# A change to a kernel

A Trainium2 kernel in raw Bass. Each change is traced through the code before it is run; then its result is given, and at the end why.

## The inputs

From the reference program:

~~~python
kernel_name = 'mk_adj_preln_d2_adj_r2_6ce142'
_drawn_inputs = setup_inputs
def setup_inputs(seed: int=0):
    np.random.seed(seed)
    _w = jnp.asarray
    def _rec_inputs():
        import jax
        import jax.numpy as jnp
        _gk = jax.random.key(seed)
        x = -0.0002928 + 1 * jax.random.normal(jax.random.fold_in(_gk, 1), (4096, 256), jnp.float32)
        _w = (1.0 + jnp.arange(4096, dtype=jnp.float32)) ** (-0.5)
        _w = _w / _w.mean()
        _pij = jnp.clip(0.000488281 * _w[:, None] * _w[None, :], 0.0, 1.0)
        _a = jax.random.uniform(jax.random.fold_in(_gk, 2), (4096, 4096)) < _pij
        _af = _a.astype(jnp.float32)
        adj = _af
        return (x, adj)
    x, adj = _rec_inputs()
    def _L0_gnn_setup():
        import jax, jax.numpy as jnp
        import numpy as np
        N = 4096
        D_IN = 256
        HEADS = 8
        DPH = 256 // HEADS
        EDGE_P = 0.01
        key = jax.random.key(seed)
        k1, k2, k3 = jax.random.split(key, 3)
        H = jax.random.normal(k1, (N, D_IN), dtype=jnp.float32)
        adj = (jax.random.uniform(k2, (N, N)) < EDGE_P).astype(jnp.float32)
        limit = float(np.sqrt(6.0 / (D_IN + DPH)))
        W = jax.random.uniform(k3, (HEADS, D_IN, DPH), jnp.float32, -limit, limit)
        b = jnp.zeros((HEADS, DPH), jnp.float32)
        return {'H': H, 'adj': adj, 'W': W, 'b': b}
    _L0_gnn_all = _L0_gnn_setup()
    _L0_gnn_in = {k: v for k, v in _L0_gnn_all.items() if k in ('W', 'b')}
    del _L0_gnn_all
    def _L1_gnn_setup():
        import jax, jax.numpy as jnp
        import numpy as np
        N = 4096
        DIN = 256
        DOUT = 256
        key = jax.random.key(seed)
        k1, k2, k3 = jax.random.split(key, 3)
        H_in = jax.random.normal(k1, (N, DIN), dtype=jnp.float32)
        u = jax.random.uniform(k2, (N, N), dtype=jnp.float32)
        upper = (u < 0.005).astype(jnp.float32)
        upper = jnp.triu(upper, k=1)
        A = upper + upper.T
        limit = np.sqrt(6.0 / (DIN + DOUT)).astype(np.float32)
        W = jax.random.uniform(k3, (DIN, DOUT), dtype=jnp.float32, minval=-limit, maxval=limit)
        return {'H_in': H_in, 'A': A, 'W': W}
    _L1_gnn_all = _L1_gnn_setup()
    _L1_gnn_in = {k: v for k, v in _L1_gnn_all.items() if k in ('W',)}
    del _L1_gnn_all
    return {'x': x, 'adj': adj, 'L0_gnn_W': _L0_gnn_in['W'], 'L0_gnn_b': _L0_gnn_in['b'], 'L1_gnn_W': _L1_gnn_in['W']}
def setup_inputs(seed=0):
    import zlib
    import numpy as np
    out = dict(_drawn_inputs(seed))
    spreads = {'L0_gnn_b': (0.0, 0.1)}
    factors = {}
    for name, (base, spread) in spreads.items():
        noise = np.random.default_rng([zlib.crc32(name.encode()), seed]).standard_normal(out[name].shape)
        drawn = base * np.exp(spread * noise) if base else spread * noise
        out[name] = jnp.asarray(drawn.astype(out[name].dtype))
    for name, factor in factors.items():
        out[name] = (out[name] * factor).astype(out[name].dtype)
    return out
~~~

## The kernel

This version passes the check below. Lines that stand in the diff are not repeated here, as marked.

~~~python
from contextlib import ExitStack
import concourse.bass as bass
from concourse import mybir
from concourse.alu_op_type import AluOpType as ALU
DT = mybir.dt
ACT = mybir.ActivationFunctionType
P = 128
N = 4096
D = 256
BLOCKS = N // P
CHUNK = 512
CHUNKS = N // CHUNK
BATCH = CHUNK // P
GROUP_BLOCKS = 2
GROUP = GROUP_BLOCKS * CHUNK
GROUPS = BLOCKS // GROUP_BLOCKS
STAGES = 4
RING = 8
KEPT_FIRST, KEPT_LAST = 1, CHUNKS - 2
KEPT = KEPT_LAST - KEPT_FIRST + 1
ALL0 = CHUNKS * GROUPS
CHECKS0 = KEPT * GROUPS
H_SCALE = 2.0 ** 11
A_UNIT = 2.0 ** -14
S_UNSCALE = 1.0 / (H_SCALE * A_UNIT)
# ... lines 26 to 36 stand in the diff
        self.engine, self.sem, self.base, self.count = engine, sem, 0, 0
    def step(self, instruction):
        instruction.then_inc(self.sem, 1)
        self.count += 1
    def settle(self):
        self.engine.wait_ge(self.sem, self.base + self.count)
    def link(self, instruction):
        self.step(instruction)
        self.settle()
def build(nc, x_in, adj_in, w0_in, w1_in, b_in, out):
    with ExitStack() as ctx:
        def sb(name, shape, dt):
            return ctx.enter_context(nc.sbuf_tensor(name, shape, dt))
        def sem(name):
            return ctx.enter_context(nc.semaphore(name))
        kept = sb("kept", [P, KEPT * GROUPS * GROUP], DT.float8e5)
        ring = sb("ring", [P, RING * GROUP], DT.float8e5)
        stage = sb("stage", [P, STAGES, GROUP], DT.float32)
        hsplit = sb("hsplit", [P, BLOCKS, 2, D], DT.float16)
        xs = sb("xs", [P, BLOCKS, D], DT.float32)
        w = sb("w", [P, 2, D], DT.float32)
        st = sb("st", [P, 2, CHUNK], DT.float32)
        bias = sb("bias", [P, D], DT.float32)
# ... lines 60 to 67 stand in the diff
        bn = sb("bn", [P, BATCH, 6], DT.float32)
        mean_twice = sb("mean_twice", [P, 2, BATCH], DT.float32)
        mean_diff = sb("mean_diff", [P, BATCH], DT.float32)
        m2_sum = sb("m2_sum", [P, BATCH], DT.float32)
        radicand = sb("radicand", [P, 2, CHUNKS, 2 * BATCH], DT.float32)
        root = sb("root", [P, 2, CHUNKS, 2 * BATCH], DT.float32)
        inv = sb("inv", [P, 2, CHUNKS, 2 * BATCH], DT.float32)
        newton = sb("newton", [P, 2 * BATCH], DT.float32)
# ... lines 76 to 83 stand in the diff
        ring16 = ring[:].bitcast(DT.uint16)
        ring32 = ring[:].bitcast(DT.uint32)
        eye32 = eye8[:].bitcast(DT.uint32)
        x_loaded = [sem(f"x_loaded{b}") for b in range(CHUNKS)]
        staged = [sem(f"staged{s}") for s in range(STAGES)]
        w_loaded = sem("w_loaded")
        bias_loaded = sem("bias_loaded")
        cast_done = sem("cast_done")
        check_done = sem("check_done")
        deg_added = sem("deg_added")
        edge_sums = sem("edge_sums")
        pe_groups = sem("pe_groups")
        s_evacuated = sem("s_evacuated")
        w_product = sem("w_product")
        w_read = sem("w_read")
        degrees_read = sem("degrees_read")
        radicand_ready = sem("radicand_ready")
        root_ready = sem("root_ready")
        norm_ready = sem("norm_ready")
        h_ready = sem("h_ready")
        split_ready = sem("split_ready")
        biased = sem("biased")
        consts = sem("consts")
        diag_added = sem("diag_added")
        out_ready = sem("out_ready")
        stored = sem("stored")
        dve_step = sem("dve_step")
        block = ctx.enter_context(nc.Block())
        def tile8(c, g):
            if KEPT_FIRST <= c <= KEPT_LAST:
                o = ((c - KEPT_FIRST) * GROUPS + g) * GROUP
                return kept[:, o:o + GROUP]
            s = g % RING
# ... lines 117 to 124 stand in the diff
                    sp.nop(nofuse=True)
                    sp.wait_ge(check_done, checks)
                src = adj_in[c, :, g * GROUP:(g + 1) * GROUP] if isinstance(c, int) else \
                    adj_in[bass.ds(c, 1), :, g * GROUP:(g + 1) * GROUP].rearrange("a p f -> (a p) f")
                sp.dma_start(stage[:, s, :], src).then_inc(staged[s], 16)
            def load_x(b):
# ... lines 131 to 204 stand in the diff
            act.activation(eye8[:], eye[:], ACT.Copy, scale=A_UNIT, saturate=False).then_inc(diag_added, 1)
            def cast(layer, c, g):
                n = load_index(layer, c, g)
                act.wait_ge(staged[n % STAGES], 16 * (n // STAGES + 1))
                if not KEPT_FIRST <= c <= KEPT_LAST:
                    u = ring_use(layer, c, g) - RING
# ... lines 211 to 218 stand in the diff
                k = 4 if layer == 0 else 8
                act.wait_ge(radicand_ready, layer * CHUNKS + b + 1)
                nc.scalar.activation(root[:, layer, b, 0:k], radicand[:, layer, b, 0:k], ACT.Sqrt
                                     ).then_inc(root_ready, 1)
            def normalise(layer, b):
                act.wait_ge(norm_ready, layer * CHUNKS + b + 1)
                if layer * CHUNKS + b >= 2:
                    act.wait_ge(split_ready, layer * CHUNKS + b - 1)
                for j in range(BATCH):
                    m = b * BATCH + j
                    last = nc.scalar.activation(hfull[:, b % 2, j, :], xs[:, m, :], ACT.Relu,
                                                bias=norm_bias[:, layer, m:m + 1], scale=norm_scale[:, layer, m:m + 1])
# ... lines 231 to 250 stand in the diff
                        evacuate(0, c - 1)
                    if g == 13:
                        square_roots(1, c - 1)
            for g in range(GROUPS):
                cast(0, CHUNKS - 1, g)
                if g == 7:
                    evacuate(0, CHUNKS - 2)
                if g == 9:
# ... lines 259 to 272 stand in the diff
            for c in range(CHUNKS - 1):
                evacuate(1, c)
            for g in range(RING, GROUPS):
                cast(1, CHUNKS - 1, g)
            evacuate(1, CHUNKS - 1)
        @block.vector
        def _(dve):
            chain = Chain(dve, dve_step)
            def statistics(layer, b):
                turn = b % 2 if layer == 0 else 0
                if layer == 0 and b > 0:
                    dve.wait_ge(radicand_ready, b)
                if layer == 0 and b > 1:
                    dve.wait_ge(norm_ready, b - 1)
                for j in range(BATCH):
                    chain.step(nc.vector.bn_stats(bn[:, j, :], block_of(xs, b * BATCH + j)))
                mean_even, m2_even, mean_odd, m2_odd = (bn[:, :, i] for i in (1, 2, 4, 5))
                chain.settle()
                chain.step(nc.vector.tensor_tensor(mean_twice[:, turn], mean_even, mean_odd, ALU.add))
                chain.step(nc.vector.tensor_tensor(mean_diff[:], mean_even, mean_odd, ALU.subtract))
                chain.step(nc.vector.tensor_tensor(m2_sum[:], m2_even, m2_odd, ALU.add))
                chain.settle()
                chain.step(nc.vector.scalar_tensor_tensor(out=mean_diff[:], in0=mean_diff[:], scalar=0.25,
                                                          in1=mean_diff[:], op0=ALU.mult, op1=ALU.mult))
                chain.step(nc.vector.tensor_scalar(m2_sum[:], m2_sum[:], 1.0 / D, EPS, ALU.mult, ALU.add))
                chain.settle()
                nc.vector.tensor_tensor(part_of(radicand, layer, b, 0, BATCH), m2_sum[:], mean_diff[:], ALU.add
                                        ).then_inc(radicand_ready, 1)
            def block_of(t, m):
                return t[:, m, :] if isinstance(m, int) else t[:, bass.ds(m, 1), :].rearrange("p a d -> p (a d)")
            def part_of(t, layer, b, lo, hi):
                v = t[:, layer]
                return v[:, b, lo:hi] if isinstance(b, int) else \
                    v[:, bass.ds(b, 1), lo:hi].rearrange("p a d -> p (a d)")
# ... lines 307 to 331 stand in the diff
                    dve.wait_ge(pe_groups, (CHUNKS - 1) * GROUPS + 2 * b + 2)
# ... lines 333 to 340 stand in the diff
                column = bad[:, index:index + 1] if isinstance(index, int) else bad[:, bass.ds(index, 1)]
# ... lines 342 to 349 stand in the diff
                elif KEPT_FIRST <= c <= KEPT_LAST:
# ... lines 351 to 423 stand in the diff
                    epilogue0(CHUNKS - 2)
                if g == 9:
# ... lines 426 to 442 stand in the diff
            epilogue1(0)
            with dve.Fori(1, CHUNKS - 2) as c:
                epilogue1(c)
            for g in range(8, 12):
                check1(CHUNKS - 1, g)
            epilogue1(CHUNKS - 2)
            for g in range(12, GROUPS):
                check1(CHUNKS - 1, g)
            epilogue1(CHUNKS - 1)
        @block.gpsimd
        def _(pool):
            pool.memset(eye[:], 0.0).then_inc(consts, 1)
            pool.wait_ge(consts, 1)
            pool.affine_select(out=eye[:], in_=eye[:], compare_op=ALU.not_equal, fill=1.0, base=0,
                               pattern=[[-1, P]], channel_multiplier=1).then_inc(consts, 1)
            pool.memset(per_edge[:], 1.0 / BYTE_UNIT).then_inc(consts, 1)
            pool.wait_ge(bias_loaded, 16)
            for b in range(CHUNKS):
                rows = xs[:, b * BATCH:(b + 1) * BATCH, :]
                pool.wait_ge(h_ready, b + 1)
                pool.tensor_tensor(rows, rows, bias[:].unsqueeze(1).to_broadcast([P, BATCH, D]), ALU.add
                                   ).then_inc(biased, 1)
            diagonals = BATCH
            step = (CHUNK + P) // 4
            def add_eye(words, base):
                for j in range(diagonals):
                    o = base + j * step
                    d = words[:, o:o + P // 4] if isinstance(o, int) else words[:, bass.ds(o, P // 4)]
                    last = nc.gpsimd.tensor_tensor(d, d, eye32, ALU.add)
                last.then_inc(diag_added, 1)
            pool.wait_ge(diag_added, 1)
            pool.wait_ge(cast_done, ALL0 + 2)
            add_eye(ring32, 0)
            with pool.Fori(KEPT_FIRST, KEPT_LAST + 1) as c:
                tile_words = GROUP // 4
                add_eye(kept32, (c - KEPT_FIRST) * (GROUPS * tile_words) + c * (2 * tile_words))
            for b in range(CHUNKS - 1):
                pool.wait_ge(out_ready, b + 1)
                pool.dma_start(out[:, b * BATCH * D:(b + 1) * BATCH * D],
                               xs[:, b * BATCH:(b + 1) * BATCH, :].rearrange("p j d -> p (j d)")).then_inc(stored, 16)
            pool.wait_ge(cast_done, ALL0 + 2 * GROUPS)
            add_eye(ring32, (GROUPS - 2) % RING * (GROUP // 4))
            b = CHUNKS - 1
            pool.wait_ge(out_ready, b + 1)
            pool.dma_start(out[:, b * BATCH * D:(b + 1) * BATCH * D],
                           xs[:, b * BATCH:(b + 1) * BATCH, :].rearrange("p j d -> p (j d)")).then_inc(stored, 16)
            pool.wait_ge(stored, 16 * CHUNKS)
def kernel(x, adj, L0_gnn_W, L0_gnn_b, L1_gnn_W):
    import numpy as np
    import concourse.bacc as bacc
    from concourse.bass_utils import run_bass_kernel_spmd
    x, adj, w0, b0, w1 = (np.asarray(a) for a in (x, adj, L0_gnn_W, L0_gnn_b, L1_gnn_W))
    arrays = {
        "x_in": np.ascontiguousarray(x.reshape(BLOCKS, P, D).transpose(1, 0, 2)).reshape(P, BLOCKS * D),
        "adj_in": np.ascontiguousarray(adj.reshape(CHUNKS, CHUNK, BLOCKS, P).transpose(0, 3, 2, 1)
                                       ).reshape(CHUNKS, P, BLOCKS * CHUNK),
        "w0_in": np.ascontiguousarray(w0.transpose(1, 0, 2)).reshape(D, D),
        "w1_in": np.ascontiguousarray(w1),
        "b_in": np.ascontiguousarray(b0).reshape(D),
    }
    nc = bacc.Bacc("TRN2", target_bir_lowering=False, num_devices=1)
    ins = [nc.dram_tensor(k, v.shape, DT.float32, kind="ExternalInput").ap() for k, v in arrays.items()]
    out = nc.dram_tensor("out", (P, BLOCKS * D), DT.float32, kind="ExternalOutput").ap()
    build(nc, *ins, out)
    r = run_bass_kernel_spmd(nc, [arrays], core_ids=[0])
    return np.ascontiguousarray(r.results[0]["out"].reshape(P, BLOCKS, D).transpose(1, 0, 2)).reshape(N, D)
~~~

## The check

Each version is built for the chip and then run in the instruction-level simulator with its race detector on. The run must end, and the outputs must be finite and agree with the reference within bounds. A version can fail by a data race, a semaphore race, a deadlock, NaN or inf, wrong values, a read of memory that it has not written, or a refusal by the build. The simulator fills memory that was never written with NaN and refuses most reads of bytes that still belong to an earlier tile.

## Change 1, to the kernel above

~~~diff
--- before.py
+++ after.py
@@ -26,11 +26,13 @@
 EPS = 1e-5
 BYTE_UNIT = 4.0
 STEPS0 = (BATCH + 5) + 6 + 1
+def position(c, g):
+    return 2 * g + c if isinstance(c, int) and c < 2 else c * GROUPS + g
 def ring_use(layer, c, g):
     return (2 * layer + (c != 0)) * GROUPS + g
 def load_index(layer, c, g):
     if layer == 0:
-        return c * GROUPS + g
+        return position(c, g)
     return ALL0 + (c != 0) * GROUPS + g
 class Chain:
     def __init__(self, engine, sem):
@@ -60,8 +62,8 @@
         hfull = sb("hfull", [P, 2, BATCH, D], DT.float32)
         bad_out = sb("bad_out", [P, GROUP], DT.uint8)
         bad = sb("bad", [P, ALL0], DT.float32)
-        byte_sum = sb("byte_sum", [P, GROUP // 2], DT.uint16)
-        edge_sum = sb("edge_sum", [P, CHUNK], DT.bfloat16)
+        byte_sum = sb("byte_sum", [P, 2, GROUP // 2], DT.uint16)
+        edge_sum = sb("edge_sum", [P, 2, CHUNK], DT.bfloat16)
         per_edge = sb("per_edge", [P, 1], DT.bfloat16)
         eye = sb("eye", [P, P], DT.float32)
         eye8 = sb("eye8", [P, P], DT.float8e5)
@@ -76,8 +78,8 @@
         norm_scale = sb("norm_scale", [P, 2, BLOCKS], DT.float32)
         norm_bias = sb("norm_bias", [P, 2, BLOCKS], DT.float32)
         ps_s = [[ctx.enter_context(nc.psum_tensor(f"ps_s{a}{q}", [P, CHUNK], DT.float32)) for q in range(2)]
-                for a in range(2)]
-        ps_w = [ctx.enter_context(nc.psum_tensor(f"ps_w{j}", [P, CHUNK], DT.float32)) for j in range(BATCH)]
+                for a in range(3)]
+        ps_w = [ctx.enter_context(nc.psum_tensor(f"ps_w{j}", [P, CHUNK], DT.float32)) for j in range(2)]
         ps_deg = ps_w[0][:, D:D + BATCH]
         kept16 = kept[:].bitcast(DT.uint16)
         kept32 = kept[:].bitcast(DT.uint32)
@@ -117,8 +119,8 @@
             return ring[:, s * GROUP:(s + 1) * GROUP]
         @block.sync
         def _(sp):
-            def load(c, g, casts, checks=None):
-                s = g % STAGES
+            def load(c, g, n, casts, checks=None):
+                s = n % STAGES
                 if casts is not None:
                     sp.wait_ge(cast_done, casts)
                 if checks is not None:
@@ -131,74 +133,98 @@
                 sp.dma_start(xs[:, b * BATCH:(b + 1) * BATCH, :],
                              x_in[:, b * BATCH * D:(b + 1) * BATCH * D].rearrange("p (j d) -> p j d", d=D)
                              ).then_inc(x_loaded[b], 16)
+            def load_w(w_in):
+                sp.dma_start(w[:], w_in.rearrange("(q p) e -> p q e", p=P)).then_inc(w_loaded, 16)
+            def free_of(n):
+                before = n - STAGES
+                return (None, None) if before < 0 else (before + 1, before // 2 + 1 if before % 2 else None)
             load_x(0)
+            for n in range(2 * GROUPS):
+                load(n % 2, n // 2, n, *free_of(n))
+                if n % 4 == 1 and n // 4 + 1 < CHUNKS:
+                    load_x(n // 4 + 1)
+                if n == 3:
+                    sp.dma_start(bias[:], b_in.partition_broadcast(P)).then_inc(bias_loaded, 16)
+                if n == 15:
+                    load_w(w0_in)
             for g in range(GROUPS):
-                load(0, g, g - STAGES + 1 if g >= STAGES else None)
-                if g % 2 == 0 and g // 2 + 1 < CHUNKS:
-                    load_x(g // 2 + 1)
-                if g == 1:
-                    sp.dma_start(bias[:], b_in.partition_broadcast(P)).then_inc(bias_loaded, 16)
-                if g == 7:
-                    sp.dma_start(w[:], w0_in.rearrange("(q p) e -> p q e", p=P)).then_inc(w_loaded, 16)
+                n = 2 * GROUPS + g
+                load(2, g, n, *(free_of(n) if g < STAGES else (n - STAGES + 1, GROUPS + g - STAGES + 1)))
+            with sp.Fori(3, KEPT_LAST + 1) as c:
+                for g in range(GROUPS):
+                    load(c, g, g, c * GROUPS + (g - STAGES + 1), (c - 1) * GROUPS + (g - STAGES + 1))
             for g in range(GROUPS):
-                load(1, g, GROUPS + g - STAGES + 1, g - STAGES + 1 if g >= STAGES else None)
-            with sp.Fori(2, KEPT_LAST + 1) as c:
+                n = load_index(0, CHUNKS - 1, g)
+                load(CHUNKS - 1, g, n, n - STAGES + 1, min(CHECKS0, CHECKS0 + g - STAGES + 1))
+            for c in (0, CHUNKS - 1):
                 for g in range(GROUPS):
-                    load(c, g, c * GROUPS + (g - STAGES + 1), (c - 1) * GROUPS + (g - STAGES + 1))
-            for g in range(GROUPS):
-                load(CHUNKS - 1, g, (CHUNKS - 1) * GROUPS + g - STAGES + 1, min(CHECKS0, CHECKS0 + g - STAGES + 1))
-            for i, c in enumerate((0, CHUNKS - 1)):
-                for g in range(GROUPS):
-                    load(c, g, ALL0 + i * GROUPS + g - STAGES + 1, max(CHECKS0, CHECKS0 + i * GROUPS + g - STAGES + 1))
-                    if c == 0 and g == 8:
+                    n = load_index(1, c, g)
+                    load(c, g, n, n - STAGES + 1, max(CHECKS0, CHECKS0 + n - ALL0 - STAGES + 1))
+                    if c == 0 and g == 4:
                         sp.wait_ge(w_product, CHUNKS * BATCH)
-                        sp.dma_start(w[:], w1_in.rearrange("(q p) e -> p q e", p=P)).then_inc(w_loaded, 16)
+                        load_w(w1_in)
         @block.tensor
         def _(pe):
             def w_products(layer, c):
                 pe.wait_ge(s_evacuated, layer * (2 * CHUNKS) + 2 * (c + 1))
                 pe.wait_ge(w_loaded, layer * 16 + 16)
+                def degrees():
+                    pe.wait_ge(edge_sums, c + 1)
+                    for i in range(BATCH):
+                        nc.tensor.matmul(ps_deg[:, i:i + 1], edge_sum[:, c % 2, i * P:(i + 1) * P], per_edge[:],
+                                         start=True, stop=True)
                 for j in range(BATCH):
-                    if c > 0:
-                        pe.wait_ge(w_read, layer * (CHUNKS * BATCH) + ((c - 1) * BATCH + j + 1))
-                    if j == 0 and c > 0:
-                        pe.wait_ge(degrees_read, c)
-                    if j == 0:
+                    if j >= 2 or c > 0:
+                        pe.wait_ge(w_read, layer * (CHUNKS * BATCH) + (c * BATCH + j - 1))
+                    if j == 2:
+                        pe.wait_ge(degrees_read, c + 1)
+                    if j == 0 and isinstance(layer, int):
+                        if layer == 0:
+                            degrees()
+                    elif j == 0:
                         with pe.If(layer == 0):
-                            pe.wait_ge(edge_sums, c + 1)
-                            for i in range(BATCH):
-                                nc.tensor.matmul(ps_deg[:, i:i + 1], edge_sum[:, i * P:(i + 1) * P], per_edge[:],
-                                                 start=True, stop=True)
+                            degrees()
                     for q in range(2):
-                        last = nc.tensor.matmul(ps_w[j][:, 0:D], st[:, q, j * P:(j + 1) * P], w[:, q, :],
+                        last = nc.tensor.matmul(ps_w[j % 2][:, 0:D], st[:, q, j * P:(j + 1) * P], w[:, q, :],
                                                 start=q == 0, stop=q == 1)
                     last.then_inc(w_product, 1)
-            if True:
-                pe.wait_ge(consts, 3)
-                with pe.Fori(0, 2) as layer:
-                    for c in range(CHUNKS):
-                        for g in range(GROUPS):
-                            if c == 0 and g % 2 == 0:
-                                pe.wait_ge(split_ready, layer * CHUNKS + (g // 2 + 1))
-                            if g // 2 == c:
-                                pe.wait_ge(diag_added, layer * (c + 1) + 1)
-                            pe.wait_ge(cast_done, c * GROUPS + g + 1)
-                            if not KEPT_FIRST <= c <= KEPT_LAST:
-                                again = ALL0 - (c != 0) * KEPT * GROUPS
-                                pe.wait_ge(cast_done, layer * again + (c * GROUPS + g + 1))
-                            pe.nop(nofuse=True)
-                            for i in range(GROUP_BLOCKS):
-                                m = g * GROUP_BLOCKS + i
-                                for q in range(2):
-                                    for part in range(2):
-                                        last = nc.tensor.matmul(
-                                            ps_s[c % 2][q][:], hsplit[:, m, part, q * P:(q + 1) * P],
-                                            tile8(c, g)[:, i * CHUNK:(i + 1) * CHUNK],
-                                            start=m == 0 and part == 0, stop=m == BLOCKS - 1 and part == 1)
-                            last.then_inc(pe_groups, 1)
-                            if c > 0 and g == 1:
-                                w_products(layer, c - 1)
-                    w_products(layer, CHUNKS - 1)
+            def products(layer, c, g):
+                if c == 0 and g % 2 == 0:
+                    pe.wait_ge(split_ready, layer * CHUNKS + (g // 2 + 1))
+                if g // 2 == c:
+                    pe.wait_ge(diag_added, layer * (c + 1) + 1)
+                pe.wait_ge(cast_done, position(c, g) + 1)
+                if not KEPT_FIRST <= c <= KEPT_LAST:
+                    again = load_index(1, c, g) - load_index(0, c, g)
+                    pe.wait_ge(cast_done, layer * again + (position(c, g) + 1))
+                pe.nop(nofuse=True)
+                for i in range(GROUP_BLOCKS):
+                    m = g * GROUP_BLOCKS + i
+                    for q in range(2):
+                        for part in range(2):
+                            last = nc.tensor.matmul(
+                                ps_s[c % 3][q][:], hsplit[:, m, part, q * P:(q + 1) * P],
+                                tile8(c, g)[:, i * CHUNK:(i + 1) * CHUNK],
+                                start=m == 0 and part == 0, stop=m == BLOCKS - 1 and part == 1)
+                last.then_inc(pe_groups, 1)
+            pe.wait_ge(consts, 3)
+            with pe.Fori(0, 2) as layer:
+                for g in range(GROUPS):
+                    products(layer, 0, g)
+                    if g == 0:
+                        with pe.If(layer == 1):
+                            w_products(0, CHUNKS - 1)
+                    products(layer, 1, g)
+                for c in range(2, CHUNKS):
+                    for g in range(GROUPS):
+                        products(layer, c, g)
+                        if c == 2 and g == 1:
+                            w_products(layer, 0)
+                        if c == 2 and g == 6:
+                            w_products(layer, 1)
+                        if c > 2 and g == 1:
+                            w_products(layer, c - 1)
+            w_products(1, CHUNKS - 1)
         @block.scalar
         def _(act):
             act.wait_ge(consts, 2)
@@ -211,8 +237,8 @@
                     if u >= 0:
                         ulayer, rest = divmod(u, 2 * GROUPS)
                         uc, ug = (CHUNKS - 1) * (rest // GROUPS), rest % GROUPS
-                        act.wait_ge(pe_groups, (ulayer * CHUNKS + uc) * GROUPS + ug + 1)
-                        act.wait_ge(deg_added, min(ALL0, (ulayer * CHUNKS + uc) * GROUPS + ug + 1))
+                        act.wait_ge(pe_groups, ulayer * ALL0 + position(uc, ug) + 1)
+                        act.wait_ge(deg_added, min(ALL0, ulayer * ALL0 + position(uc, ug) + 1))
                 nc.scalar.activation(tile8(c, g), stage[:, n % STAGES, :], ACT.Copy, scale=A_UNIT,
                                      saturate=False).then_inc(cast_done, 1)
             def square_roots(layer, b):
@@ -231,20 +257,34 @@
                 last.then_inc(h_ready, 1)
             def evacuate(layer, c):
                 k = layer * CHUNKS + c
-                act.wait_ge(pe_groups, (k + 1) * GROUPS)
+                act.wait_ge(pe_groups, layer * ALL0 + position(c, GROUPS - 1) + 1)
                 if k > 0:
                     act.wait_ge(w_product, BATCH * k)
                 for q in range(2):
-                    nc.scalar.activation(st[:, q, :], ps_s[c % 2][q][:], ACT.Copy, scale=S_UNSCALE
+                    nc.scalar.activation(st[:, q, :], ps_s[c % 3][q][:], ACT.Copy, scale=S_UNSCALE
                                          ).then_inc(s_evacuated, 1)
             square_roots(0, 0)
+            normalise(0, 0)
             for b in range(CHUNKS):
                 cast(0, 0, 2 * b)
+                cast(0, 1, 2 * b)
                 if b + 1 < CHUNKS:
                     square_roots(0, b + 1)
-                normalise(0, b)
                 cast(0, 0, 2 * b + 1)
-            for c in range(1, CHUNKS - 1):
+                if b + 1 < CHUNKS:
+                    normalise(0, b + 1)
+                cast(0, 1, 2 * b + 1)
+            for g in range(GROUPS):
+                cast(0, 2, g)
+                if g == 2:
+                    evacuate(0, 0)
+                if g == 6:
+                    evacuate(0, 1)
+                if g == 10:
+                    square_roots(1, 0)
+                if g == 15:
+                    square_roots(1, 1)
+            for c in range(3, CHUNKS - 1):
                 for g in range(GROUPS):
                     cast(0, c, g)
                     if g == 7:
@@ -259,14 +299,18 @@
                     square_roots(1, CHUNKS - 2)
                 if g in (10, 12, 14):
                     normalise(1, (g - 10) // 2)
-            for g in range(RING):
+            for g in range(STAGES):
                 cast(1, 0, g)
-                if g % 2 == 0:
-                    normalise(1, 3 + g // 2)
+                if g < 2:
+                    normalise(1, 3 + g)
             evacuate(0, CHUNKS - 1)
+            normalise(1, 5)
             square_roots(1, CHUNKS - 1)
-            normalise(1, CHUNKS - 1)
-            for g in range(RING, GROUPS):
+            cast(1, 0, STAGES)
+            normalise(1, 6)
+            cast(1, 0, STAGES + 1)
+            normalise(1, 7)
+            for g in range(STAGES + 2, GROUPS):
                 cast(1, 0, g)
             for g in range(RING):
                 cast(1, CHUNKS - 1, g)
@@ -307,25 +351,33 @@
             def four_of(t, layer, b):
                 v = t[:, layer, :]
                 return v[:, b * BATCH:(b + 1) * BATCH] if isinstance(b, int) else v[:, bass.ds(b * BATCH, BATCH)]
-            def scales(layer, b):
+            def scales(layer, b, between=()):
+                between = list(between)
+                def link(instruction):
+                    chain.step(instruction)
+                    if between:
+                        between.pop(0)()
+                    chain.settle()
                 k = BATCH * (layer + 1)
                 rad, iv = part_of(radicand, layer, b, 0, k), part_of(inv, layer, b, 0, k)
                 nw = newton[:, 0:k]
                 dve.wait_ge(root_ready, b + (layer * CHUNKS + 1))
-                chain.link(nc.vector.reciprocal(iv, part_of(root, layer, b, 0, k)))
-                chain.link(nc.vector.tensor_tensor(nw, iv, iv, ALU.mult))
-                chain.link(nc.vector.tensor_tensor(nw, nw, rad, ALU.mult))
-                chain.link(nc.vector.tensor_scalar(nw, nw, -0.5, 1.5, ALU.mult, ALU.add))
-                chain.link(nc.vector.tensor_tensor(iv, iv, nw, ALU.mult))
+                link(nc.vector.reciprocal(iv, part_of(root, layer, b, 0, k)))
+                link(nc.vector.tensor_tensor(nw, iv, iv, ALU.mult))
+                link(nc.vector.tensor_tensor(nw, nw, rad, ALU.mult))
+                link(nc.vector.tensor_scalar(nw, nw, -0.5, 1.5, ALU.mult, ALU.add))
+                link(nc.vector.tensor_tensor(iv, iv, nw, ALU.mult))
                 if layer == 0:
-                    chain.link(nc.vector.tensor_scalar(four_of(norm_scale, 0, b), iv, H_SCALE, None, ALU.mult))
+                    link(nc.vector.tensor_scalar(four_of(norm_scale, 0, b), iv, H_SCALE, None, ALU.mult))
                 else:
-                    chain.link(nc.vector.scalar_tensor_tensor(
+                    link(nc.vector.scalar_tensor_tensor(
                         out=four_of(norm_scale, 1, b), in0=part_of(inv, 1, b, 0, BATCH), scalar=H_SCALE,
                         in1=part_of(inv, 1, b, BATCH, 2 * BATCH), op0=ALU.mult, op1=ALU.mult))
                 nc.vector.scalar_tensor_tensor(
                     out=four_of(norm_bias, layer, b), in0=mean_twice[:, b % 2 if layer == 0 else 0], scalar=-0.5,
                     in1=four_of(norm_scale, layer, b), op0=ALU.mult, op1=ALU.mult).then_inc(norm_ready, 1)
+                for work in between:
+                    work()
             def split(layer, b):
                 dve.wait_ge(h_ready, layer * CHUNKS + b + 1)
                 if layer == 1:
@@ -333,8 +385,8 @@
                 high, low = (hsplit[:, b * BATCH:(b + 1) * BATCH, i, :] for i in range(2))
                 chain.link(nc.vector.tensor_copy(high, hfull[:, b % 2]))
                 nc.vector.tensor_tensor(low, hfull[:, b % 2], high, ALU.subtract).then_inc(split_ready, 1)
-            def check(index, g, staged_count):
-                s = g % STAGES
+            def check(index, n, staged_count):
+                s = n % STAGES
                 dve.wait_ge(staged[s], staged_count)
                 if not (isinstance(index, int) and index == 0):
                     dve.wait_ge(check_done, index)
@@ -342,8 +394,8 @@
                 nc.vector.scalar_tensor_tensor(out=bad_out[:], in0=stage[:, s, :], scalar=1.0, in1=stage[:, s, :],
                                                op0=ALU.is_equal, op1=ALU.not_equal, accum_out=column
                                                ).then_inc(check_done, 1)
-            def add_degrees(c, g):
-                dve.wait_ge(cast_done, c * GROUPS + (g + 1))
+            def add_degrees(c, g, turn):
+                dve.wait_ge(cast_done, position(c, g) + 1)
                 words = GROUP // 2
                 if not isinstance(c, int):
                     tile = kept16[:, bass.ds(c * (GROUPS * words) + (g - GROUPS * KEPT_FIRST) * words, words)]
@@ -351,73 +403,89 @@
                     tile = kept16[:, ((c - KEPT_FIRST) * GROUPS + g) * words:((c - KEPT_FIRST) * GROUPS + g + 1) * words]
                 else:
                     tile = ring16[:, g % RING * words:(g % RING + 1) * words]
+                total = byte_sum[:, turn]
                 if g == 0:
-                    if not (isinstance(c, int) and c == 0):
-                        dve.wait_ge(edge_sums, c)
-                    nc.vector.tensor_copy(byte_sum[:], tile).then_inc(deg_added, 1)
+                    if not (isinstance(c, int) and c < 2):
+                        dve.wait_ge(edge_sums, c - 1)
+                    nc.vector.tensor_copy(total, tile).then_inc(deg_added, 1)
                 else:
-                    dve.wait_ge(deg_added, c * GROUPS + g)
-                    nc.vector.tensor_tensor(byte_sum[:], byte_sum[:], tile, ALU.add).then_inc(deg_added, 1)
-            def fold_degrees(c):
+                    dve.wait_ge(deg_added, position(c, g) - (isinstance(c, int) and c < 2))
+                    nc.vector.tensor_tensor(total, total, tile, ALU.add).then_inc(deg_added, 1)
+            def fold_degrees(c, turn):
                 half = GROUP // 4
-                dve.wait_ge(deg_added, c * GROUPS + GROUPS)
-                chain.link(nc.vector.tensor_tensor(byte_sum[:, 0:half], byte_sum[:, 0:half], byte_sum[:, half:],
-                                                   ALU.add))
-                nc.vector.tensor_copy(edge_sum[:], byte_sum[:, 0:half].bitcast(DT.uint8)).then_inc(edge_sums, 1)
+                low, high = byte_sum[:, turn, 0:half], byte_sum[:, turn, half:]
+                dve.wait_ge(deg_added, position(c, GROUPS - 1) + 1)
+                chain.link(nc.vector.tensor_tensor(low, low, high, ALU.add))
+                nc.vector.tensor_copy(edge_sum[:, turn], low.bitcast(DT.uint8)).then_inc(edge_sums, 1)
             def epilogue0(c):
                 dve.wait_ge(biased, c + 1)
+                dve.wait_ge(w_product, c * BATCH + 1)
+                nc.vector.tensor_scalar(part_of(radicand, 1, c, BATCH, 2 * BATCH), ps_deg, 1.0, None, ALU.add
+                                        ).then_inc(degrees_read, 1)
                 for j in range(BATCH):
                     dve.wait_ge(w_product, c * BATCH + (j + 1))
                     rows = block_of(xs, c * BATCH + j)
-                    nc.vector.tensor_tensor(rows, ps_w[j][:, 0:D], rows, ALU.add).then_inc(w_read, 1)
-                dve.wait_ge(w_read, c * BATCH + BATCH)
+                    nc.vector.tensor_tensor(rows, ps_w[j % 2][:, 0:D], rows, ALU.add).then_inc(w_read, 1)
                 dve.wait_ge(radicand_ready, c + CHUNKS)
                 dve.wait_ge(norm_ready, c + CHUNKS)
-                nc.vector.tensor_scalar(part_of(radicand, 1, c, BATCH, 2 * BATCH), ps_deg, 1.0, None, ALU.add
-                                        ).then_inc(degrees_read, 1)
+                dve.wait_ge(w_read, c * BATCH + BATCH)
+                dve.nop(nofuse=True)
                 statistics(1, c)
             def epilogue1(c):
                 if not (isinstance(c, int) and c == 0):
                     dve.wait_ge(out_ready, c)
                 for j in range(BATCH):
                     dve.wait_ge(w_product, c * BATCH + (CHUNKS * BATCH + j + 1))
-                    nc.vector.tensor_scalar(hfull[:, 0, j, :], ps_w[j][:, 0:D], part_of(inv, 1, c, BATCH + j, BATCH + j + 1),
+                    nc.vector.tensor_scalar(hfull[:, 0, j, :], ps_w[j % 2][:, 0:D], part_of(inv, 1, c, BATCH + j, BATCH + j + 1),
                                             0.0, ALU.mult, ALU.max).then_inc(w_read, 1)
                 dve.wait_ge(w_read, c * BATCH + (CHUNKS * BATCH + BATCH))
                 rows = xs[:, c * BATCH:(c + 1) * BATCH, :] if isinstance(c, int) else xs[:, bass.ds(c * BATCH, BATCH), :]
                 nc.vector.tensor_tensor(rows, hfull[:, 0], rows, ALU.add).then_inc(out_ready, 1)
-            for b in range(CHUNKS + 2):
-                if b < CHUNKS:
-                    dve.wait_ge(x_loaded[b], 16)
-                    statistics(0, b)
-                if 1 <= b <= CHUNKS:
-                    scales(0, b - 1)
-                if b >= 2:
-                    split(0, b - 2)
-                    add_degrees(0, 2 * (b - 2))
-                    add_degrees(0, 2 * (b - 2) + 1)
-            fold_degrees(0)
-            def chunk0(c, staged_base):
+            dve.wait_ge(x_loaded[0], 16)
+            statistics(0, 0)
+            scales(0, 0)
+            for b in range(CHUNKS):
+                split(0, b)
+                work = []
+                for g in (2 * b, 2 * b + 1):
+                    n = position(1, g)
+                    work.append(lambda g=g, n=n: check(g, n, 16 * (n // STAGES + 1)))
+                    work.append(lambda g=g: add_degrees(0, g, 0))
+                    work.append(lambda g=g: add_degrees(1, g, 1))
+                if b + 1 < CHUNKS:
+                    dve.wait_ge(x_loaded[b + 1], 16)
+                    statistics(0, b + 1)
+                    work.pop(0)()
+                    scales(0, b + 1, work)
+                else:
+                    for w_ in work:
+                        w_()
+            fold_degrees(0, 0)
+            fold_degrees(1, 1)
+            def checked_chunk(c, turn, staged_base):
                 for g in range(GROUPS):
                     check((c - 1) * GROUPS + g, g, staged_base + 16 * (g // STAGES + 1))
-                    add_degrees(c, g)
-                    if g == 3 and not (isinstance(c, int) and c == 1):
+                    add_degrees(c, g, turn)
+                    if isinstance(c, int) and c == 2:
+                        if g == 6:
+                            epilogue0(0)
+                        if g == 9:
+                            scales(1, 0)
+                    elif g == 3:
                         scales(1, c - 2)
                     if g == 12:
                         epilogue0(c - 1)
-                fold_degrees(c)
-            chunk0(1, 16 * GROUPS // STAGES)
+                fold_degrees(c, turn)
+            checked_chunk(2, 0, 2 * 16 * GROUPS // STAGES)
             before = chain.count
-            per_chunk = None
-            with dve.Fori(2, KEPT_LAST + 1) as c:
-                chain.base, chain.count = 0, 0
-                per_chunk = STEPS0
-                chain.base = c * per_chunk + (before - 2 * per_chunk)
-                chunk0(c, c * (16 * GROUPS // STAGES))
-                assert chain.count == per_chunk, chain.count
-            chain.base, chain.count = 0, before + (KEPT_LAST - 1) * per_chunk
+            with dve.Fori(3, KEPT_LAST, 2) as c:
+                chain.base, chain.count = (c - 3) * STEPS0 + before, 0
+                checked_chunk(c, 1, c * (16 * GROUPS // STAGES))
+                checked_chunk(c + 1, 0, (c + 1) * (16 * GROUPS // STAGES))
+                assert chain.count == 2 * STEPS0, chain.count
+            chain.base, chain.count = 0, before + (KEPT_LAST - 2) * STEPS0
             for g in range(GROUPS):
-                add_degrees(CHUNKS - 1, g)
+                add_degrees(CHUNKS - 1, g, 1)
                 if g == 1:
                     scales(1, CHUNKS - 3)
                 if g == 8:
@@ -426,17 +494,22 @@
                     scales(1, CHUNKS - 2)
                 if g in (11, 13, 15):
                     split(1, (g - 11) // 2)
-            fold_degrees(CHUNKS - 1)
+            fold_degrees(CHUNKS - 1, 1)
             def check1(c, g):
                 n = load_index(1, c, g)
-                check(CHECKS0 + n - ALL0, n % STAGES, 16 * (n // STAGES + 1))
-            for b in range(3, CHUNKS - 1):
-                split(1, b)
-                check1(0, b - 3)
+                check(CHECKS0 + n - ALL0, n, 16 * (n // STAGES + 1))
+            for g in range(STAGES):
+                check1(0, g)
+                if g == 1:
+                    split(1, 3)
+            split(1, 4)
             epilogue0(CHUNKS - 1)
+            split(1, 5)
             scales(1, CHUNKS - 1)
-            split(1, CHUNKS - 1)
-            for g in range(4, GROUPS):
+            split(1, 6)
+            check1(0, STAGES)
+            split(1, 7)
+            for g in range(STAGES + 1, GROUPS):
                 check1(0, g)
             for g in range(8):
                 check1(CHUNKS - 1, g)
~~~

### Trace

1. The diff in order, no judgement.
 - `position(c, g)`: chunks 0 and 1 interleave as 2g+c; `load_index` follows it.
 - `byte_sum` and `edge_sum` gain a two-way `turn` dimension.
 - `ps_s` grows to 3×2 tiles, `ps_w` shrinks to 2; `ps_deg` stays in `ps_w[0]`.
 - SP: stage slot `n % STAGES`; new load order, `free_of(n)`, `load_w`.
 - PE: `w_products` with `ps_w[j % 2]`, new `w_read` and `degrees_read` waits; `products` interleaves chunks 0 and 1; `w_products(0, 7)` moves under `pe.If(layer == 1)`.
 - ACT: ring waits through `position`; `evacuate` on `c % 3`; new cast, normalise and evacuate order.
 - DVE: `scales(..., between)`, `check` by n, `add_degrees` and `fold_degrees` by turn, reordered `epilogue0`, new opening loop, `checked_chunk`, loop of step 2, new tail.

2. PSUM. Six `ps_s` tiles of [128, 512] fp32 take one 2 KiB bank each; two `ps_w` make eight banks, which is exactly what PSUM has per the Trainium skill's PSUM page. Columns 256–259 of `ps_w[0]` hold the degrees. The j=0 product with `start` clears written-bits of that bank but not data, so the degree values survive to be read.

3. Is `ps_w[0]` overwritten before it is read? With c=1: j=0 waits `w_read` ≥ 3 (chunk 0's j=2 read), j=1 waits ≥ 4, j=2 waits ≥ 5 and `degrees_read` ≥ 2, j=3 waits ≥ 6. `epilogue0` reads `ps_deg` after `w_product` ≥ 4c+1, while PE can only be in the other bank. For layer 1 with c=0 no `w_read` wait is taken at j=0, but `split(1, 7)` on DVE comes after `epilogue0(7)` waited `w_read` ≥ 32, and PE passed `split_ready` ≥ 16 earlier. Each reuse has its wait.

4. Loads. n=4 is (0,2), slot 0: `free_of` gives `before`=0, waits `cast_done` ≥ 1 and no check. n=5, slot 1: before=1, waits `cast_done` ≥ 2 and `check_done` ≥ 1. So the first four loads need nothing, and cast order (0,0), (1,0), (0,1), (1,1) should fill `cast_done` 1 to 4. Slots agree.

5. ACT's opening order, unrolled. `square_roots(0, 0)`, `normalise(0, 0)`; then b=0: `cast(0, 0, 0)` (cast_done 1), `cast(0, 1, 0)` (2), `square_roots(0, 1)`, `cast(0, 0, 1)` (3), then `normalise(0, b + 1)`, that is `normalise(0, 1)`, and only then `cast(0, 1, 2 * b + 1)`, that is `cast(0, 1, 1)` (4). `normalise(0, 1)` opens with `act.wait_ge(norm_ready, layer * CHUNKS + b + 1)`, so value 2.

6. DVE's opening order. `statistics(0, 0)`, `scales(0, 0)` with empty `between` (norm_ready 1). Then b=0: `split(0, 0)` needs `h_ready` 1, supplied by `normalise(0, 0)`. `work` is built for g=0 and g=1: check(0), add_degrees(0,0), add_degrees(1,0), check(1), add_degrees(0,1), add_degrees(1,1): six items. `statistics(0, 1)` raises `radicand_ready` to 2, which lets ACT's `square_roots(0, 1)` run. `work.pop(0)()` issues check(0), and five items go into `scales(0, 1, work)`.

7. Does any of those five need something that comes only after `scales(0, 1)`? Its layer-0 path has six `link` calls, each doing `between.pop(0)()` between `chain.step` and `chain.settle`.
 - reciprocal: `add_degrees(0, 0, 0)`, waits `cast_done` ≥ position(0,0)+1 = 1. Met.
 - first mult: `add_degrees(1, 0, 1)`, ≥ 2. Met.
 - second mult: check of (1,1), n=3, `staged[3]` ≥ 16. Met.
 - tensor_scalar: `add_degrees(0, 1, 0)`, ≥ position(0,1)+1 = 3. `cast(0, 0, 1)` is ahead of `normalise(0, 1)`, so met.
 - third mult: `add_degrees(1, 1, 1)`, `dve.wait_ge(cast_done, position(c, g) + 1)` = position(1,1)+1 = 4.
 - norm_scale: `between` is empty.
 The `scalar_tensor_tensor` with `.then_inc(norm_ready, 1)` comes after all six.

8. Follow the fifth. `cast_done` 4 comes from `cast(0, 1, 1)`, the fourth cast in ACT's program. ACT stands before it at `normalise(0, 1)`, waiting for `norm_ready` ≥ 2. That increment belongs to the instruction closing `scales(0, 1)`, behind DVE's wait for `cast_done` ≥ 4. Could another instruction raise either? Only `cast` increments `cast_done` (the `eye8` activation increments `diag_added`), and only `scales` increments `norm_ready`. The architecture page of the Trainium skill gives each engine its own instruction stream, synchronised only through semaphores, and its PSUM page calls the ScalarE and VectorE queues strict FIFO; neither stream steps past its wait. ACT and DVE hold each other for ever.

9. Does timing matter? No: both orders are program text, and the values 4 and 2 are fixed. The later trips b=1..6 have the same shape: g=2b+1 needs position(1, 2b+1)+1 = 4b+4 casts, with only 4b+3 ahead of `normalise(0, b + 1)`. The first trip already stops.

10. Remaining places. Chain counts: nine steps in `statistics`, six in `scales`, one in fold make 16 = `STEPS0`; the loop c=3, 5 covers chunks 3 to 6, and the count after it is before + 4·16. `edge_sum` turns match `c % 2`. `evacuate(0, 1)` at g=6 needs `w_product` 4, and `epilogue0(0)` at DVE's g=6 supplies the reads it depends on; no cycle there. Ring waits: `cast(0, 0, 8)` needs `pe_groups` ≥ 1 and `deg_added` ≥ 1, consistent with position order.

11. Weighing. The PSUM rotation, turns and counts close. The ACT/DVE cycle in the first trip of the opening loop is certain on every schedule and comes before any output is formed. The forecast is a deadlock between `add_degrees(1, 1, 1)` inside `scales(0, 1)` and `normalise(0, 1)`.

Verdict before the run: it deadlocks (chance of passing: 3 in 100).

### Result

The version deadlocked.

~~~text
DeadlockException: Deadlock detected!
simulate(): machine quiescent with 21 timeline(s) still parked — deadlock:
  core 0 I-2388: parked on SemWait { wait: SyncWait { sync_type: semaphore, id: 125, ant_name: Some("norm_ready"), wait_mode: sem_ge_imm, wait_value: Some(2), wait_reg: None }, receive_overhead_ns: 8 }
  core 0 I-3065: parked on SemWait { wait: SyncWait { sync_type: semaphore, id: 114, ant_name: Some("cast_done"), wait_mode: sem_ge_imm, wait_value: Some(4), wait_reg: None }, receive_overhead_ns: 11 }
  core 0 I-4900: parked on SemWait { wait: SyncWait { sync_type: semaphore, id: 126, ant_name: Some("h_ready"), wait_mode: sem_ge_imm, wait_value: Some(2), wait_reg: None }, receive_overhead_ns: 35 }
[cut]
~~~

## Trying a fix

Step 8 found it: `norm_ready` 2 is the wait in ACT's `normalise(0, 1)`, `cast_done` 4 that of `add_degrees(1, 1, 1)` inside `scales(0, 1)`; `h_ready` 2 follows. The repair puts each trip's fourth cast ahead of `normalise(0, b + 1)`, which also covers step 9's later trips.

~~~diff
--- before.py
+++ after.py
@@ -272,7 +272,7 @@
                     square_roots(0, b + 1)
                 cast(0, 0, 2 * b + 1)
+                cast(0, 1, 2 * b + 1)
                 if b + 1 < CHUNKS:
                     normalise(0, b + 1)
-                cast(0, 1, 2 * b + 1)
             for g in range(GROUPS):
                 cast(0, 2, g)
~~~

All 4b+4 casts now precede `normalise(0, b + 1)`, so every item in `between` can finish. The moved cast needs load n=4b+3, which waits for `cast_done` 4b and `check_done` 2b, both supplied by the previous trip; chunk 1 is kept, so no ring wait is added. Semaphore totals and memory stay unchanged. The remaining risk is a race or cycle in later chunks that the first deadlock hid; the printed waits there appear to close. Chance of passing: 88 in 100.

The patched version passed the check.

The run confirms that the swap removes the cycle and that no later fault stops the simulated run; the patched version was not run on a chip. The patch cures the fault and keeps all interleaved work; it gives up only issuing `normalise(0, b + 1)` before each trip's fourth cast. The DVE side could be mended instead, by running `add_degrees(1, 2 * b + 1, 1)` after `scales`. The forecast's load waits apply from b=1; load n=3 waits for nothing.

## Why change 1 failed

The deciding rule is code order plus the pages of the Trainium skill that the trace names: each engine has its own stream and meets the others only through semaphores, so a wait inside a chain must be met by what the other engine issues before it waits on that chain. Before the change, `scales` held no cast wait and `add_degrees` followed `split`. A chip running the same orders would hang too.

The trace in hindsight. Steps 5 to 8 decided it, and both parked values are those the trace computed. The recount holds: six links, five pieces, 4b+4 casts needed against 4b+3 ahead, nine plus six plus one chain steps.

The failing run settles only that the first trip stops. The patched version leaves the PSUM rotation, the turns and the loop counts as they were and passed, so the closings of steps 2, 3, 4 and 10 met no objection in the simulator.

To carry over. When work that waits on another engine is interleaved inside a chain that ends in an increment, list what that engine issues before it waits, directly or through a third engine, on that increment, and check that every interleaved wait on that engine is met by that list.
